# A change to a kernel

A Trainium2 kernel in raw Bass. Each change is traced through the code before it is run; then its result is given, and at the end why.

## The inputs

From the reference program:

~~~python
kernel_name = 'mk_conv_preact_d2_conv_nhwc768_r2_94e408'
~~~

The reference program's inputs, by name, type and shape:

~~~text
x: float32 [4, 32, 32, 384]
L0_conv_in_proj_w: float32 [384, 384]
L0_conv_conv_w: float32 [192, 1, 3, 3]
L0_conv_conv_b: float32 [192]
L0_conv_x_proj_w: float32 [4, 56, 192]
L0_conv_dt_projs_w: float32 [4, 192, 24]
L0_conv_dt_projs_b: float32 [4, 192]
L0_conv_A_logs: float32 [768, 16]
L0_conv_Ds: float32 [768]
L0_conv_out_norm_g: float32 [192]
L0_conv_out_norm_b: float32 [192]
L0_conv_out_proj_w: float32 [384, 192]
L1_conv_w_qkv: float32 [384, 1152]
L1_conv_b_qkv: float32 [1152]
L1_conv_w_proj: float32 [384, 384]
L1_conv_b_proj: float32 [384]
L1_conv_rel_pos_h: float32 [95, 32]
L1_conv_rel_pos_w: float32 [95, 32]
~~~

## The kernel

This version passes the check below. Parts that the changes do not touch are left out, as marked.

~~~python
from contextlib import ExitStack
import concourse.bass as bass
from concourse import mybir
P = 128
B, IMG, C = 4, 32, 384
L = IMG * IMG
CT = C // P
HALF = L // 2
DI, NST, RANK, DIRS = 192, 16, 24, 4
SEQ = DIRS * DI // P
XT = 64
ITEMS = SEQ * NST
NH, HD = 12, 32
HG = P // HD
GROUPS = NH // HG
QB = L // P
STEPS = QB * HG
REL = 2 * IMG - 1
ATT_SCALE = float(HD) ** -0.5
GN_EPS = 1e-5
LN_EPS = 1e-5
SMALL = 2.0 ** -7
DT_AT, EXP_AT, LN_AT, SERIES_AT, SERIES_END_AT, THIRD_AT, PICK_AT, DELTA_AT, DU_AT = 6, 7, 9, 7, 8, 11, 9, 11, 13
C_LAG, ACC_LAG = 3, 5
A_LOG_MAX = 80.0
TILE_ORDER = [0, 3, 1, 4, 2, 5]
F32 = mybir.dt.float32
BF16 = mybir.dt.bfloat16
U8 = mybir.dt.uint8
ALU = mybir.AluOpType
ACT = mybir.ActivationFunctionType
AX_X = mybir.AxisListType.X
KEPT = {
# ... lines 34 to 36 left out
SCAN_MATS = {"w_in": (3 * P, C), "w_xdbl": (3 * P, 2 * P), "w_dt": (P, SEQ * P)}
ATT_MATS = {"w_qkv": (3 * P, 3 * C), "cos": (P, L), "sin": (P, L)}
TAIL_MATS = {"w_out": (2 * P, C), "w_proj": (3 * P, C)}
COLS = {
    "conv_w": 2 * 9, "conv_b": 2, "dt_b": SEQ, "a_log": SEQ * NST, "skip": 2 * DIRS,
    "norm_g": 2, "norm_b": 2, "b_qkv": 9, "b_proj": 3,
}
class Signal:
    def __init__(self, sem, per_image, unit=1):
        self.sem, self.per_image, self.unit = sem, per_image, unit
    def after(self, b, n):
        return n * self.unit
def build(nc, x, mats, cols, sel_in, onehot, out):
    ctx = ExitStack()
    with ctx:
        def sb(name, shape, dt=F32):
            return ctx.enter_context(nc.sbuf_tensor(name, shape, dt))
        def signal(name, per_image, unit=1):
            return Signal(ctx.enter_context(nc.semaphore(name)), per_image, unit)
        X = sb("residual", [P, CT, L])
        XN = sb("normed", [P, CT, L])
        W = {}
        for name, (rows, width) in (KEPT | TAIL_MATS).items():
            W[name] = sb(name, [min(rows, P), max(rows // P, 1), width])
        COL = {name: sb(name, [P, width]) for name, width in COLS.items()}
# ... lines 62 to 77 left out
        arena = sb("arena", [P, M0 * HALF + 34 * L])
        PS = ctx.enter_context(nc.psum_tensor("PS", [P, 8 * HALF], F32))
        def banks(k, n=2):
            return PS[:, k * HALF:(k + n) * HALF]
        PADDED = PS[:, 2 * HALF:2 * HALF + (IMG // 2 + 2) * IMG]
        def place_mats(which, at):
            for name, (rows, width) in which.items():
                k = max(rows // P, 1)
                W[name] = arena[:, at:at + k * width].rearrange("p (k c) -> p k c", k=k)
                at += k * width
            return at
        at = place_mats(SCAN_MATS, 0)
        SEL = arena[0:3 * 2 * NST, at:at + 3 * NST * P // 2].bitcast(BF16).rearrange("p (s c) -> p s c", c=P)
        place_mats(ATT_MATS, 0)
        def from_mats(k, n=1):
            o = M0 * HALF + k * L
            return arena[:, o:o + n * L].rearrange("p (n l) -> p n l", n=n)
        U, YSB, ZS, DTS = from_mats(0, 3), from_mats(3, 3), from_mats(6, 2), from_mats(8)[:, 0, :]
        BCS = from_mats(9, 2).rearrange("p n l -> p (n l)").bitcast(BF16).rearrange("p (g l) -> p g l", g=4)
        DELTA, DU = from_mats(11, 2), from_mats(13, 2)
        SE, SQ3, SR = [from_mats(15 + k)[:, 0, :] for k in range(3)]
        MASK = from_mats(18)[:, 0, 0:L // 4].bitcast(U8)
        R3, R_HC = 3, 4
        HS, DA, BSB, DBU, HC = (from_mats(19, 2), from_mats(21, 3), from_mats(24, R3), from_mats(27, R3),
                                from_mats(30, R_HC))
        CONV = from_mats(19, 2)
        BCP = from_mats(21, 2).rearrange("p n l -> p (n l)").bitcast(BF16)[:, 0:3 * L].rearrange(
            "p (a l) -> p a l", a=3)
        REST = from_mats(23, 2)
        YF, SQ, RSTD = from_mats(11, 2), from_mats(13, 2), from_mats(15)[:, 0, :]
        QX, KX = from_mats(19, HG), from_mats(23, HG)
        V = from_mats(0, 3).rearrange("p n l -> p (n l)").rearrange("p (t c) -> p t c", t=QB)
        OT = from_mats(3, 3)
        PR = from_mats(6, 2)
        QKC = from_mats(8, 3)
        RELC = from_mats(30, 4).rearrange("p (g a) l -> p g a l", g=2)
        PT = from_mats(11, 8).rearrange("p n l -> p (n l)").rearrange("p (s j t q) -> p s j t q", s=2, j=HG, t=QB)
        RAW = [from_mats(k)[:, 0, h * HALF:(h + 1) * HALF] for k in (27, 17) for h in range(2)]
        RT1, RT2 = [from_mats(28 + k)[:, 0, :].rearrange("p (s l) -> p s l", s=2) for k in range(2)]
        OUT = from_mats(27, 3)
        RT = from_mats(10)[:, 0, :]
# ... lines 119 to 121 left out
        a_exp = ctx.enter_context(nc.semaphore("a_exp"))
        image_done = ctx.enter_context(nc.semaphore("image_done"))
        clearing = ctx.enter_context(nc.semaphore("clearing"))
        image_open = ctx.enter_context(nc.semaphore("image_open"))
# ... lines 126 to 130 left out
        out_stored = ctx.enter_context(nc.semaphore("out_stored"))
        conv_input_done = ctx.enter_context(nc.semaphore("conv_input_done"))
# ... lines 133 to 147 left out
        xdbl_psum = signal("xdbl_psum", 2)
        dts_saved = signal("dts_saved", 1)
        bc_hi = signal("bc_hi", 1)
        bc_mid = signal("bc_mid", 1)
        bc_split = signal("bc_split", 1)
        bcs_loaded = signal("bcs_loaded", 12, 16)
        bslot_full = signal("bslot_full", ITEMS + SEQ)
        bslot_free = signal("bslot_free", ITEMS + SEQ)
        cslot_full = signal("cslot_full", ITEMS)
        soft_e = signal("soft_e", SEQ)
        soft_ln = signal("soft_ln", SEQ)
        soft_q = signal("soft_q", SEQ)
        soft_q2 = signal("soft_q2", SEQ)
        soft_q3 = signal("soft_q3", SEQ)
        soft_log = signal("soft_log", SEQ)
        delta_ready = signal("delta_ready", SEQ)
        du_ready = signal("du_ready", SEQ)
        da_ready = signal("da_ready", ITEMS)
        dbu_ready = signal("dbu_ready", ITEMS)
# ... lines 167 to 208 left out
        def steps(eng, sig, b):
            count = [0]
            def link(ins):
                count[0] += 1
                ins.then_inc(sig.sem, 1)
                eng.wait_ge(sig.sem, sig.after(b, count[0]))
            return link
        per_image = range(x_loaded.sem.num, act_step.sem.num + 1)
        def leave_image(eng, b):
            eng.sem_inc(image_done, 1)
            eng.wait_ge(image_open, b + 1)
        PREPARED = [(0, "q"), (0, "k"), (1, "q"), (2, "q"), (1, "k"), (2, "k")]
        PLACE = {(0, "q"): 0, (0, "k"): 1, (1, "q"): 0, (2, "q"): 2, (1, "k"): 1, (2, "k"): 1}
        JOBS = [[(kind, n) for kind in ("proj", "turn", "rel") for n in range(4)],
# ... lines 223 to 226 left out
        START = [(m, ()) for m in range(5)] + [(5, (0,)), (6, ()), (7, (1,)), (8, (2,)), (9, (3,)), (10, (4,)),
                                               (11, (5,)), (None, (6, 7))]
        JOB_AT = [{2 + m * 7 // 5: m for m in range(len(JOBS[1]))}, {6 + 4 * m: m for m in range(len(JOBS[2]))}, {}]
        ROPE_FOR, REL_FOR = [4, 10, 12], [4, 12, 12]
        def job_bank(phase, m):
            return 7 if phase else 4 + m % 4
        def last_use(n):
            return n - 4 if n < 6 else n - 2
        LATE = [("sums", 0), ("norm", 0, 0), ("norm", 1, 0), ("sums", 1), ("norm", 0, 1), ("norm", 1, 1),
                ("next",), None, None, ("sums", 2), ("norm", 2, 0), ("proj", 0, 0), ("proj", 1, 0), ("proj", 2, 0)]
        LATE_AT = {2 * m + 2: job for m, job in enumerate(LATE) if job}
        def norm_count(g, h):
            return 2 * h + g + 1 if g < 2 else 5 + h
        N_COLUMNS = len(COLS) + 1
        LATER = [name for name in KEPT if name != "group_mean"]
        N_CONST = len(LATER) + len(TAIL_MATS)
        block = ctx.enter_context(nc.Block())
        @block.sync
        def _(sp):
            def load_mats(which, sig):
                for name in which:
                    rows = which[name][0]
                    at = W[name][:, :, :] if name in KEPT or name in TAIL_MATS else W[name]
                    sp.dma_start(at, mats[name].rearrange("(k p) c -> p k c", k=max(rows // P, 1))
                                 ).then_inc(sig.sem, 16)
            def load_scan(i, sig):
                sp.dma_start(XN[:, :, :], x[bass.ds(i, 1), :, :].rearrange("o (k p) l -> p (o k) l", p=P)
                             ).then_inc(sig.sem, 16)
                load_mats(SCAN_MATS, sig)
                sp.dma_start(SEL, sel_in).then_inc(sig.sem, 16)
            sp.sem_inc(out_stored, 2 * 16)
            sp.dma_start(XN[:, :, :], x[0:1, :, :].rearrange("o (k p) l -> p (o k) l", p=P)).then_inc(first_x.sem, 16)
            for name in COLS:
                sp.dma_start(COL[name][:, :], cols[name]).then_inc(columns.sem, 16)
            load_mats({"group_mean": KEPT["group_mean"]}, columns)
            load_mats(SCAN_MATS, first_mats)
            sp.dma_start(SEL, sel_in).then_inc(first_mats.sem, 16)
            load_mats({name: KEPT[name] for name in LATER}, consts)
            load_mats(TAIL_MATS, consts)
            with sp.Fori(0, B) as b:
                sp.dma_start(X[:, :, :], x[bass.ds(b, 1), :, :].rearrange("o (k p) l -> p (o k) l", p=P)
                             ).then_inc(x_loaded.sem, 16)
                sp.wait_ge(out_stored, 2 * 16 * (b + 1))
                for part, ready in enumerate((bc_hi, bc_mid, bc_split)):
                    sp.wait_ge(ready.sem, ready.after(b, 1))
                    for g in range(4):
                        sp.dma_start(BCS[32 * part:32 * part + 32, g, :], BCP[32 * g:32 * g + 32, part, :]
                                     ).then_inc(bcs_loaded.sem, 16)
                sp.wait_ge(acc_done.sem, acc_done.after(b, ITEMS))
                load_mats(ATT_MATS, att_loaded)
                for j in range(HG):
                    sp.dma_start(KX[HD:3 * HD, j, :], onehot).then_inc(onehot_loaded.sem, 16)
                def operands(g, j):
                    rows = slice(HD * j, HD * j + HD)
                    return [(QX[0:HD, j, :], QKC[rows, PLACE[g, "q"], :]),
                            (KX[0:HD, j, :], QKC[rows, PLACE[g, "k"], :]),
                            (QX[HD:2 * HD, j, :], RELC[j::HG, g // 2, 0, :]),
                            (QX[2 * HD:3 * HD, j, :], RELC[j::HG, g // 2, 1, :])]
                for k, (ready, count) in enumerate(((rope_ready, 2), (rope_ready, 4), (rel_saved, 2), (rel_saved, 4))):
                    sp.wait_ge(ready.sem, ready.after(b, count))
                    for j in range(HG):
                        dst, src = operands(0, j)[k]
                        sp.dma_start(dst, src).then_inc(head_loaded[j].sem, 16)
                for g in range(1, GROUPS):
                    sp.wait_ge(rope_ready.sem, rope_ready.after(b, ROPE_FOR[g]))
                    sp.wait_ge(rel_saved.sem, rel_saved.after(b, REL_FOR[g]))
                    for j in range(HG):
                        sp.wait_ge(s_psum.sem, s_psum.after(b, STEPS * g - HG + j + 1))
                        for dst, src in operands(g, j):
                            sp.dma_start(dst, src).then_inc(head_loaded[j].sem, 16)
                load_scan((b + 1) % B, next_loaded)
                for h in range(2):
                    sp.wait_ge(pj_read.sem, pj_read.after(b, CT * (h + 1)))
                    at = slice(h * HALF, (h + 1) * HALF)
                    sp.dma_start(out[bass.ds(b, 1), :, at].rearrange("o (k p) l -> p (o k) l", p=P), OUT[:, :, at]
                                 ).then_inc(out_stored, 16)
                sp.wait_ge(image_done, 4 * b + 4)
                sp.sem_inc(clearing, 1)
                sp.sem_clear(per_image)
                sp.sem_inc(image_open, 1)
            sp.wait_ge(out_stored, 2 * 16 * (B + 1))
        @block.tensor
        def _(pe):
            pe.wait_ge(columns.sem, 16 * N_COLUMNS)
            def half_product(dst, h, pairs):
                for k, (lhs, rhs) in enumerate(pairs):
                    last = pe.matmul(dst, lhs, rhs(h), start=(k == 0), stop=(k == len(pairs) - 1))
                return last
            def product(dst, pairs):
                for h in range(2):
                    for k, (lhs, rhs) in enumerate(pairs):
                        last = pe.matmul(dst[:, h * HALF:(h + 1) * HALF], lhs, rhs(h),
                                         start=(k == 0), stop=(k == len(pairs) - 1))
                return last
            def flat(ap):
                return lambda h: ap[:, h * HALF:(h + 1) * HALF]
            def turned(ap):
                return lambda h: ap.rearrange("p (w h) -> p h w", h=IMG)[:, h * (IMG // 2):(h + 1) * (IMG // 2), :]
            def group_stats(ready, done, n, bank):
                pe.wait_ge(ready.sem, n)
                for m in range(CT):
                    near = [k for k in range(CT) if abs(k - m) <= 1]
                    for k in near:
                        last = pe.matmul(PS[:, bank * HALF + 2 * m:bank * HALF + 2 * m + 2],
                                         W["group_mean"][:, k, m * P:(m + 1) * P], mv[:, k, :],
                                         start=(k == near[0]), stop=(k == near[-1]), skip_group_check=True)
                last.then_inc(done.sem, 1)
            group_stats(first_gn[0], first_gn[1], 1, 7)
            pe.wait_ge(xn_first.sem, 1)
            pe.wait_ge(first_mats.sem, first_mats.after(0, len(SCAN_MATS) + 1))
            xn = [flat(XN[:, k, :]) for k in range(CT)]
            def conv_input():
                product(banks(4), [(W["w_in"][:, k, 0:P], xn[k]) for k in range(CT)]).then_inc(conv_input_done, 1)
            conv_input()
            with pe.Fori(0, B) as b:
# ... lines 342 to 352 left out
                def x_proj(which, k):
                    for h in range(2):
                        last = pe.matmul(banks(4 + 2 * which + h, 1), W["w_xdbl"][:, k, which * P:(which + 1) * P],
                                         U[:, k, h * HALF:(h + 1) * HALF], start=(k == 0), stop=(k == 2),
                                         skip_group_check=True)
                    return last
                slot = [0]
                def b_slot():
                    if slot[0]:
                        pe.wait_ge(bslot_free.sem, bslot_free.after(b, slot[0]))
                    slot[0] += 1
                def dt_product(s):
                    b_slot()
                    t = TILE_ORDER[s]
                    product(banks(0), [(W["w_dt"][:, 0, t * P:(t + 1) * P], flat(DTS))]
                            ).then_inc(bslot_full.sem, 1)
                def broadcast(dst, i, c):
                    s, n = divmod(i, NST)
                    t = TILE_ORDER[s]
                    return product(dst, [(SEL[:, (t % 3) * NST + n, :], flat(BCS[0:96, 2 * (t // 3) + c, :]))])
                def c_product(i):
                    if i >= 2:
                        pe.wait_ge(hc_ready.sem, hc_ready.after(b, i - 1))
                    broadcast(banks(2 + 2 * (i % 2)), i, 1).then_inc(cslot_full.sem, 1)
                def accumulate(i):
                    pe.wait_ge(hc_ready.sem, hc_ready.after(b, i + 1))
                    pair, k = divmod(i, 2 * NST)
                    if k == 0 and pair:
                        pe.wait_ge(y_saved.sem, y_saved.after(b, pair))
                    for h in range(2):
                        last = pe.matmul(banks(6)[:, h * HALF:(h + 1) * HALF], W["ident"][:, 0, :],
                                         HC[:, i % R_HC, h * HALF:(h + 1) * HALF],
                                         start=(k == 0), stop=(k == 2 * NST - 1), skip_group_check=True)
                    last.then_inc(acc_done.sem, 1)
# ... lines 387 to 395 left out
                pe.wait_ge(dts_saved.sem, dts_saved.after(b, 1))
                dt_product(0)
                pe.wait_ge(consts.sem, 16 * N_CONST)
                pe.wait_ge(bcs_loaded.sem, bcs_loaded.after(b, 12))
                for i in range(ITEMS):
                    s, n = divmod(i, NST)
                    b_slot()
                    broadcast(banks(0), i, 0).then_inc(bslot_full.sem, 1)
                    if n == DT_AT and s < SEQ - 1:
                        dt_product(s + 1)
                    if i >= C_LAG:
                        c_product(i - C_LAG)
                    if i >= ACC_LAG:
                        accumulate(i - ACC_LAG)
                def bank(k, h):
                    return banks(2 * k + h, 1)
                low, high, idn = W["to_low"][:, 0, :], W["to_high"][:, 0, :], W["ident"][:, 0, :]
                def add_sums(dst, h, lhs, rhs, start=False, stop=False):
                    return pe.matmul(dst, lhs, rhs(h), start=start, stop=stop, skip_group_check=True)
                for i in range(ITEMS, ITEMS + ACC_LAG):
                    if i - C_LAG < ITEMS:
                        c_product(i - C_LAG)
                    accumulate(i - ACC_LAG)
                    if i == ITEMS:
                        pe.wait_ge(bslot_free.sem, bslot_free.after(b, ITEMS + SEQ))
                        for h in range(2):
                            add_sums(bank(0, h), h, idn, flat(YSB[:, 0, :]), start=True)
                    elif i == ITEMS + 1:
                        for h in range(2):
                            add_sums(bank(0, h), h, low, turned(YSB[:, 1, :]))
                    elif i == ITEMS + 2:
                        pe.wait_ge(hc_ready.sem, hc_ready.after(b, ITEMS - 1))
                        for h in range(2):
                            add_sums(bank(1, h)[0:XT, :], h, idn[:, 0:XT], flat(YSB[:, 1, :]), start=True)
# ... lines 430 to 451 left out
                pe.wait_ge(xn_ready.sem, xn_ready.after(b, 1))
                pe.wait_ge(att_loaded.sem, att_loaded.after(b, len(ATT_MATS)))
                def value_product(t, k):
                    if t >= 4 and k == 0:
                        pe.wait_ge(v_saved.sem, v_saved.after(b, t - 3))
                    last = pe.matmul(banks(t % 4, 1)[:, 0:C], XN[:, k, t * P:(t + 1) * P],
                                     W["w_qkv"][:, k, 2 * C:3 * C], start=(k == 0), stop=(k == CT - 1))
                    if k == CT - 1:
                        last.then_inc(v_psum.sem, 1)
# ... lines 461 to 498 left out
                def scores(s):
                    g, k = divmod(s, STEPS)
                    qb, j = divmod(k, HG)
                    if qb == 0:
                        pe.wait_ge(head_loaded[j].sem, head_loaded[j].after(b, 4 * (g + 1)))
                    if s >= 2:
                        pe.wait_ge(exp_done.sem, exp_done.after(b, s - 1))
                    product(banks(2 * (s % 2)), [(QX[0:3 * HD, j, qb * P:(qb + 1) * P], flat(KX[0:3 * HD, j, :]))]
                            ).then_inc(s_psum.sem, 1)
                def turn_probs(s):
                    pe.wait_ge(exp_done.sem, exp_done.after(b, s + 1))
                    if s:
                        pe.wait_ge(pt_saved.sem, pt_saved.after(b, s))
                    for t in range(QB):
                        last = pe.transpose(banks(4)[:, t * P:(t + 1) * P], PR[:, s % 2, t * P:(t + 1) * P], idn)
                    last.then_inc(pt_psum.sem, 1)
                def weigh(n):
                    g = n // QB
                    pe.wait_ge(pt_saved.sem, pt_saved.after(b, HG * (n + 1)))
                    if n:
                        pe.wait_ge(o_saved.sem, o_saved.after(b, n))
                    for t in range(QB):
                        for j in range(HG):
                            head = HG * g + j
                            last = pe.matmul(banks(6, 1)[HD * j:HD * j + HD, (n % 2) * P:(n % 2 + 1) * P],
                                             V[:, t, head * HD:(head + 1) * HD], PT[:, n % 2, j, t, :],
                                             start=(t == 0), stop=(t == QB - 1), skip_group_check=True)
                    last.then_inc(o_psum.sem, 1)
# ... lines 527 to 562 left out
                def project(m, ks):
                    for k in ks:
                        last = pe.matmul(banks(m, 1), W["w_proj"][:, k, m * P:(m + 1) * P], OT[:, k, HALF:L],
                                         start=(k == 0), stop=(k == CT - 1), skip_group_check=True)
                    return last
# ... lines 568 to 602 left out
        def _(dve):
# ... lines 604 to 613 left out
            def half_stats(src, h):
                for k in range(CT):
                    last = dve.bn_stats(bn[:, k, h, :], src[:, k, h * HALF:(h + 1) * HALF])
                return last
            def group_moments(link, stats):
                for k in range(CT):
                    last = dve.bn_aggr(mv[:, k, :], bn[:, k, :, :])
                link(last)
                link(dve.tensor_tensor(g_tmp[:, :], mv[:, :, 0], mv[:, :, 0], ALU.mult))
                dve.tensor_tensor(mv[:, :, 1], mv[:, :, 1], g_tmp[:, :], ALU.add).then_inc(stats.sem, 1)
            def group_variance(link, psum, var, n, bank):
                dve.wait_ge(psum.sem, n)
                link(dve.tensor_copy(gs[:, :, :], PS[:, bank * HALF:bank * HALF + 2 * CT].rearrange(
                    "p (m t) -> p m t", t=2)))
                link(dve.tensor_tensor(g_tmp[:, :], gs[:, :, 0], gs[:, :, 0], ALU.mult))
                link(dve.tensor_tensor(g_tmp[:, :], gs[:, :, 1], g_tmp[:, :], ALU.subtract))
                dve.tensor_scalar(g_tmp[:, :], g_tmp[:, :], GN_EPS, None, ALU.add).then_inc(var.sem, 1)
            def normalise(rstd, n, src, at=slice(0, L)):
                dve.wait_ge(rstd.sem, n)
                for k in range(CT):
                    last = dve.tensor_scalar(XN[:, k, at], src[:, k, at], gs[:, k, 0:1], g_rstd[:, k:k + 1],
                                             ALU.subtract, ALU.mult)
                return last
# ... lines 637 to 642 left out
            with dve.Fori(0, B) as b:
# ... lines 644 to 672 left out
                def soft_series(s):
                    dve.wait_ge(soft_e.sem, soft_e.after(b, s + 1))
                    dve.tensor_scalar(MASK, SE, SMALL, None, ALU.is_lt)
                    dve.scalar_tensor_tensor(out=SQ3, in0=SE, scalar=-1.5, in1=SE, op0=ALU.add,
                                             op1=ALU.mult).then_inc(soft_q2.sem, 1)
                def soft_series_end(s):
                    dve.wait_ge(soft_q2.sem, soft_q2.after(b, s + 1))
                    dve.scalar_tensor_tensor(out=SQ3, in0=SQ3, scalar=3.0, in1=SE, op0=ALU.add,
                                             op1=ALU.mult).then_inc(soft_q.sem, 1)
                def soft_pick(s):
                    dve.wait_ge(soft_ln.sem, soft_ln.after(b, s + 1))
                    dve.wait_ge(soft_q3.sem, soft_q3.after(b, s + 1))
                    dve.copy_predicated(DELTA[:, s % 2, :], MASK, SQ3).then_inc(soft_log.sem, 1)
                def scan(i):
                    s = i // NST
                    dve.wait_ge(da_ready.sem, da_ready.after(b, i + 1))
                    dve.wait_ge(dbu_ready.sem, dbu_ready.after(b, i + 1))
                    if i >= 2:
                        dve.wait_ge(hc_ready.sem, hc_ready.after(b, i - 1))
                    step = 1 if TILE_ORDER[s] < 3 else -1
                    dve.tensor_tensor_scan(HS[:, i % 2, ::step], DA[:, i % 3, ::step], DBU[:, i % R3, ::step],
                                           0.0, ALU.mult, ALU.add).then_inc(scan_done.sem, 1)
                def times_c(i):
                    dve.wait_ge(scan_done.sem, scan_done.after(b, i + 1))
                    dve.wait_ge(cslot_full.sem, cslot_full.after(b, i + 1))
                    if i >= R_HC:
                        dve.wait_ge(acc_done.sem, acc_done.after(b, i - R_HC + 1))
                    dve.tensor_tensor(HC[:, i % R_HC, :], HS[:, i % 2, :], banks(2 + 2 * (i % 2)), ALU.mult
                                      ).then_inc(hc_ready.sem, 1)
# ... lines 702 to 706 left out
                dve.wait_ge(soft_log.sem, soft_log.after(b, 1))
                dve.tensor_tensor(DELTA[:, 0, :], DELTA[:, 0, :], SR, ALU.add).then_inc(delta_ready.sem, 1)
                dve.wait_ge(delta_ready.sem, delta_ready.after(b, 1))
                dve.tensor_tensor(DU[:, 0, :], DELTA[:, 0, :], U[:, TILE_ORDER[0] % 3, :], ALU.mult
                                  ).then_inc(du_ready.sem, 1)
                dve.wait_ge(du_ready.sem, du_ready.after(b, 1))
                dve.wait_ge(bslot_free.sem, bslot_free.after(b, 1 + dt_before(0)))
                dve.tensor_tensor(DBU[:, 0, :], DU[:, 0, :], BSB[:, 0, :], ALU.mult).then_inc(dbu_ready.sem, 1)
                for i in range(ITEMS):
                    s, n = divmod(i, NST)
                    scan(i)
                    if i:
                        times_c(i - 1)
# ... lines 720 to 726 left out
                def half(h):
                    return slice(h * HALF, (h + 1) * HALF)
                def bank(k, h):
                    return banks(2 * k + h, 1)
# ... lines 731 to 803 left out
                def save_turned(s):
                    n = s // HG
                    dve.wait_ge(pt_psum.sem, pt_psum.after(b, s + 1))
                    if n >= 2:
                        dve.wait_ge(o_psum.sem, o_psum.after(b, n - 1))
                    dve.tensor_copy(PT[:, n % 2, s % HG, :, :], banks(4).rearrange("p (t q) -> p t q", t=QB)
                                    ).then_inc(pt_saved.sem, 1)
# ... lines 811 to 834 left out
                def invert_sums(which):
                    last_step = (2 * STEPS, 2 * STEPS + STEPS // 2, 3 * STEPS)[which]
                    rows = row_sum[:, :, 0:2 * HG] if which == 0 else \
                        row_sum[:, (which - 1) * QB // 2:which * QB // 2, 2 * HG:3 * HG]
                    dve.wait_ge(exp_done.sem, exp_done.after(b, last_step))
                    dve.reciprocal(rows, rows).then_inc(rs_ready.sem, 1)
# ... lines 841 to 873 left out
        def _(act):
# ... lines 875 to 885 left out
            with act.Fori(0, B) as b:
                link = steps(act, act_step, b)
                def by_column(ap):
                    return ap.rearrange("p (h w) -> p w h", h=IMG)
                def grid(ap):
                    return ap.rearrange("p (w h) -> p w h", h=IMG)
                for m, src in ((0, banks(4)), (1, PADDED[:, IMG:(IMG // 2 + 1) * IMG])):
# ... lines 893 to 901 left out
                act.activation(ZS[:, 0, :], banks(0), ACT.Silu)
                act.activation(ZS[0:XT, 1, :], banks(6)[0:XT, :], ACT.Silu).then_inc(z_read.sem, 1)
                act.activation(grid(U[XT:P, 1, :]), by_column(CONV[0:XT, 0, :]), ACT.Silu)
                act.activation(grid(U[0:XT, 2, :]), by_column(CONV[XT:P, 0, :]), ACT.Silu)
# ... lines 906 to 909 left out
                    last = act.activation(grid(U[XT:P, 2, :])[:, :, h * (IMG // 2):(h + 1) * (IMG // 2)],
                                          src.rearrange("p (h w) -> p w h", w=IMG), ACT.Silu)
                last.then_inc(u_ready.sem, 1)
                act.preload_act_table_set("natural_log_exp_and_others")
                act.wait_ge(xdbl_psum.sem, xdbl_psum.after(b, 1))
                act.activation(DTS, banks(4), ACT.Copy).then_inc(dts_saved.sem, 1)
                slot = [0]
                def soft(s):
                    t = TILE_ORDER[s]
                    slot[0] += 1
                    act.wait_ge(bslot_full.sem, bslot_full.after(b, slot[0]))
                    bias = COL["dt_b"][:, t:t + 1]
                    if s:
                        act.wait_ge(delta_ready.sem, delta_ready.after(b, s))
                    link(act.activation(SE, banks(0), ACT.Abs, bias=bias))
                    act.activation(SR, banks(0), ACT.Relu, bias=bias).then_inc(bslot_free.sem, 1)
                def soft_exp(s):
                    act.activation(SE, SE, ACT.Exp, scale=-1.0).then_inc(soft_e.sem, 1)
                def soft_log1p(s):
                    act.wait_ge(soft_e.sem, soft_e.after(b, s + 1))
                    act.activation(DELTA[:, s % 2, :], SE, ACT.Ln, bias=one[:, 0:1]).then_inc(soft_ln.sem, 1)
                def soft_third(s):
                    act.wait_ge(soft_q.sem, soft_q.after(b, s + 1))
                    act.activation(SQ3, SQ3, ACT.Copy, scale=1.0 / 3.0).then_inc(soft_q3.sem, 1)
                def decay(i):
                    s, n = divmod(i, NST)
                    if n == 0:
                        act.wait_ge(delta_ready.sem, delta_ready.after(b, s + 1))
                    if i >= 3:
                        act.wait_ge(scan_done.sem, scan_done.after(b, i - 2))
                    at = TILE_ORDER[s] * NST + n
                    act.activation(DA[:, i % 3, :], DELTA[:, s % 2, :], ACT.Exp, bias=a_inf[:, at:at + 1],
                                   scale=a_neg[:, at:at + 1]).then_inc(da_ready.sem, 1)
                act.wait_ge(xdbl_psum.sem, xdbl_psum.after(b, 2))
                act.activation(BCP[:, 0, :], banks(6), ACT.Copy).then_inc(bc_hi.sem, 1)
                soft(0)
                soft_exp(0)
                soft_log1p(0)
                for i in range(ITEMS):
                    s, n = divmod(i, NST)
                    slot[0] += 1
                    act.wait_ge(bslot_full.sem, bslot_full.after(b, slot[0]))
                    if i >= R3:
                        act.wait_ge(dbu_ready.sem, dbu_ready.after(b, i - R3 + 1))
                    act.activation(BSB[:, i % R3, :], banks(0), ACT.Copy).then_inc(bslot_free.sem, 1)
                    decay(i)
                    if n == DT_AT and s < SEQ - 1:
                        soft(s + 1)
                    if n == EXP_AT and s < SEQ - 1:
                        soft_exp(s + 1)
                    if n == LN_AT and s < SEQ - 1:
# ... lines 961 to 964 left out
                    if (k == ACC_LAG - 1 and pair) or i == ITEMS - 1:
                        done = pair if i != ITEMS - 1 else pair + 1
                        act.wait_ge(acc_done.sem, acc_done.after(b, 2 * NST * done))
                        act.activation(YSB[:, done - 1, :], banks(6), ACT.Copy).then_inc(y_saved.sem, 1)
                def half(h):
                    return slice(h * HALF, (h + 1) * HALF)
                for h in range(2):
                    act.wait_ge(yc_ready.sem, yc_ready.after(b, h + 1))
                    act.activation(SQ[:, 0, half(h)], YF[:, 0, half(h)], ACT.Square)
                    act.activation(SQ[0:XT, 1, half(h)], YF[0:XT, 1, half(h)], ACT.Square).then_inc(sq_ready.sem, 1)
                for h in range(2):
                    act.wait_ge(var_psum.sem, var_psum.after(b, h + 1))
                    link(act.activation(RSTD[:, half(h)], banks(6 + h, 1), ACT.Ln, bias=eps[:, 0:1]))
                    act.activation(RSTD[:, half(h)], RSTD[:, half(h)], ACT.Exp, scale=-0.5).then_inc(rstd_ready.sem, 1)
                def group_rstd(n):
                    act.wait_ge(gn_var.sem, gn_var.after(b, n))
                    link(act.activation(g_rstd[:, :], g_tmp[:, :], ACT.Ln))
                    act.activation(g_rstd[:, :], g_rstd[:, :], ACT.Exp, scale=-0.5).then_inc(gn_rstd.sem, 1)
                group_rstd(1)
                def save_v(t):
                    act.wait_ge(v_psum.sem, v_psum.after(b, t + 1))
                    act.activation(V[:, t, :], banks(t % 4, 1)[:, 0:C], ACT.Copy).then_inc(v_saved.sem, 1)
                def job(phase, m):
                    kind, n = JOBS[phase][m]
                    if kind != "proj":
                        return
                    act.wait_ge(proj_psum.sem, proj_psum.after(b, n + 1))
                    if n >= 4:
                        act.wait_ge(turn_psum.sem, turn_psum.after(b, last_use(n) + 1))
                        act.wait_ge(cos_done.sem, cos_done.after(b, last_use(n) + 1))
                    g, side = PREPARED[n // 2]
                    bias = COL["b_qkv"][:, g:g + 1] if side == "q" else bk_scaled[:, g:g + 1]
                    act.activation(RAW[n if n < 4 else n % 2], banks(job_bank(phase, m), 1), ACT.Identity, bias=bias,
                                   scale=1.0 if side == "q" else ATT_SCALE).then_inc(raw_saved.sem, 1)
                def save_turned(s):
                    n = s // HG
                    act.wait_ge(pt_psum.sem, pt_psum.after(b, s + 1))
                    if n >= 2:
                        act.wait_ge(o_psum.sem, o_psum.after(b, n - 1))
                    act.activation(PT[:, n % 2, s % HG, :, :], banks(4).rearrange("p (t q) -> p t q", t=QB),
                                   ACT.Copy).then_inc(pt_saved.sem, 1)
                def save_sums(n):
                    g, qb = divmod(n, QB)
                    act.wait_ge(o_psum.sem, o_psum.after(b, n + 1))
                    act.activation(OT[:, g, qb * P:(qb + 1) * P], banks(6, 1)[:, (n % 2) * P:(n % 2 + 1) * P],
                                   ACT.Copy).then_inc(o_saved.sem, 1)
# ... lines 1011 to 1036 left out
        def _(pool):
            with pool.Fori(0, B) as b:
                def delta(s):
                    pool.wait_ge(soft_log.sem, soft_log.after(b, s + 1))
                    pool.tensor_tensor(DELTA[:, s % 2, :], DELTA[:, s % 2, :], SR, ALU.add
                                       ).then_inc(delta_ready.sem, 1)
                def times_u(s):
                    pool.wait_ge(delta_ready.sem, delta_ready.after(b, s + 1))
                    pool.tensor_tensor(DU[:, s % 2, :], DELTA[:, s % 2, :], U[:, TILE_ORDER[s] % 3, :], ALU.mult
                                       ).then_inc(du_ready.sem, 1)
                pool.wait_ge(dbu_ready.sem, dbu_ready.after(b, 1))
                for i in range(1, ITEMS):
                    s, n = divmod(i, NST)
                    if n == 0:
                        pool.wait_ge(du_ready.sem, du_ready.after(b, s + 1))
                    pool.wait_ge(bslot_free.sem, bslot_free.after(b, i + 1 + dt_before(i)))
                    if i >= R3:
                        pool.wait_ge(scan_done.sem, scan_done.after(b, i - R3 + 1))
                    pool.tensor_tensor(DBU[:, i % R3, :], DU[:, s % 2, :], BSB[:, i % R3, :], ALU.mult
                                       ).then_inc(dbu_ready.sem, 1)
                    if s < SEQ - 1 and n == DELTA_AT:
                        delta(s + 1)
                    if s < SEQ - 1 and n == DU_AT:
                        times_u(s + 1)
                pool.wait_ge(att_loaded.sem, att_loaded.after(b, len(ATT_MATS)))
                for n in range(2 * len(PREPARED)):
                    tensor, h = divmod(n, 2)
                    at = slice(h * HALF, (h + 1) * HALF)
                    pool.wait_ge(raw_saved.sem, raw_saved.after(b, n + 1))
                    pool.tensor_tensor(RT1[:, h, :], RAW[n if n < 4 else n % 2], W["cos"][:, 0, at], ALU.mult
                                       ).then_inc(cos_done.sem, 1)
                    pool.wait_ge(cos_done.sem, cos_done.after(b, n + 1))
                    pool.wait_ge(sin_done.sem, sin_done.after(b, n + 1))
                    if n in (4, 10):
                        for loaded in head_loaded:
                            pool.wait_ge(loaded.sem, loaded.after(b, 4 if n == 4 else 8))
                    pool.tensor_tensor(QKC[:, PLACE[PREPARED[tensor]], at], RT1[:, h, :], RT2[:, h, :], ALU.add
                                       ).then_inc(rope_ready.sem, 1)
                leave_image(pool, b)
def dt_before(i):
    s, n = divmod(i, NST)
    return 1 + s + (1 if n > DT_AT and s < SEQ - 1 else 0)
def kernel(x, L0_conv_in_proj_w, L0_conv_conv_w, L0_conv_conv_b, L0_conv_x_proj_w, L0_conv_dt_projs_w,
           L0_conv_dt_projs_b, L0_conv_A_logs, L0_conv_Ds, L0_conv_out_norm_g, L0_conv_out_norm_b,
           L0_conv_out_proj_w, L1_conv_w_qkv, L1_conv_b_qkv, L1_conv_w_proj, L1_conv_b_proj,
           L1_conv_rel_pos_h, L1_conv_rel_pos_w):
    import ml_dtypes
    import numpy as np
# ... lines 1085 to 1087 left out
    def halves(v, twice=False):
        v = np.asarray(v)
        o = np.zeros((P, 2) + v.shape[1:], f)
        o[:, 0] = v[:P]
        o[:XT, 1] = v[P:]
        if twice:
            o[XT:, 1] = v[P:]
        return o
    def tiles(v):
        return np.ascontiguousarray(np.asarray(v).reshape(-1, P).T)
    mats, cols = {}, {}
# ... lines 1099 to 1102 left out
        order = k % 2
# ... lines 1104 to 1122 left out
    rows = (np.arange(P) % HD) // 2
# ... lines 1124 to 1141 left out
        mats[name] = rel.reshape(P, HG * REL)
# ... lines 1143 to 1158 left out
    onehot = np.zeros((2 * IMG, L), f)
# ... lines 1160 to 1164 left out
    def given(name, a, dtype=f):
        a = np.ascontiguousarray(a, dtype)
        arrays[name] = a
        return nc.dram_tensor(name, a.shape, mybir.dt.from_np(a.dtype), kind="ExternalInput").ap()
    x_ap = given("x_in", xt)
    mat_aps = {k: given(k + "_in", v) for k, v in mats.items()}
    col_aps = {k: given(k + "_in", v) for k, v in cols.items()}
    sel_ap = given("sel_in", sel, ml_dtypes.bfloat16)
    onehot_ap = given("onehot_in", onehot)
    out_ap = nc.dram_tensor("out_t", (B, C, L), F32, kind="ExternalOutput").ap()
    build(nc, x_ap, mat_aps, col_aps, sel_ap, onehot_ap, out_ap)
    r = run_bass_kernel_spmd(nc, [arrays], core_ids=[0])
    got = np.asarray(r.results[0]["out_t"])
    return np.ascontiguousarray(got.transpose(0, 2, 1)).reshape(B, IMG, IMG, C)
~~~

## The check

Each version is built for the chip and then run in the instruction-level simulator with its race detector on. The run must end, and the outputs must be finite and agree with the reference within bounds. A version can fail by a data race, a semaphore race, a deadlock, NaN or inf, wrong values, a read of memory that it has not written, or a refusal by the build. The simulator fills memory that was never written with NaN and refuses most reads of bytes that still belong to an earlier tile.

## Change 1, to the kernel above

~~~diff
--- before.py
+++ after.py
@@ -22,6 +22,7 @@
 SMALL = 2.0 ** -7
 DT_AT, EXP_AT, LN_AT, SERIES_AT, SERIES_END_AT, THIRD_AT, PICK_AT, DELTA_AT, DU_AT = 6, 7, 9, 7, 8, 11, 9, 11, 13
 C_LAG, ACC_LAG = 3, 5
+R3 = 3
 A_LOG_MAX = 80.0
 TILE_ORDER = [0, 3, 1, 4, 2, 5]
 F32 = mybir.dt.float32
@@ -46,7 +47,7 @@
         self.sem, self.per_image, self.unit = sem, per_image, unit
     def after(self, b, n):
         return n * self.unit
-def build(nc, x, mats, cols, sel_in, onehot, out):
+def build(nc, x, mats, cols, sel_in, onehot, b_rows, out):
     ctx = ExitStack()
     with ctx:
         def sb(name, shape, dt=F32):
@@ -97,10 +98,11 @@
         DELTA, DU = from_mats(11, 2), from_mats(13, 2)
         SE, SQ3, SR = [from_mats(15 + k)[:, 0, :] for k in range(3)]
         MASK = from_mats(18)[:, 0, 0:L // 4].bitcast(U8)
-        R3, R_HC = 3, 4
+        R_HC = 4
         HS, DA, BSB, DBU, HC = (from_mats(19, 2), from_mats(21, 3), from_mats(24, R3), from_mats(27, R3),
                                 from_mats(30, R_HC))
         CONV = from_mats(19, 2)
+        BROWS = from_mats(20)[:, 0, :]
         BCP = from_mats(21, 2).rearrange("p n l -> p (n l)").bitcast(BF16)[:, 0:3 * L].rearrange(
             "p (a l) -> p a l", a=3)
         REST = from_mats(23, 2)
@@ -151,8 +153,11 @@
         bc_mid = signal("bc_mid", 1)
         bc_split = signal("bc_split", 1)
         bcs_loaded = signal("bcs_loaded", 12, 16)
-        bslot_full = signal("bslot_full", ITEMS + SEQ)
-        bslot_free = signal("bslot_free", ITEMS + SEQ)
+        b_saved = signal("b_saved", 1)
+        b_stored = signal("b_stored", 2, 16)
+        b_loaded = [signal(f"b_loaded_{r}", 2 * SEQ * NST, 16) for r in range(R3)]
+        dt_full = signal("dt_full", SEQ)
+        dt_free = signal("dt_free", SEQ)
         cslot_full = signal("cslot_full", ITEMS)
         soft_e = signal("soft_e", SEQ)
         soft_ln = signal("soft_ln", SEQ)
@@ -267,11 +272,24 @@
                 sp.dma_start(X[:, :, :], x[bass.ds(b, 1), :, :].rearrange("o (k p) l -> p (o k) l", p=P)
                              ).then_inc(x_loaded.sem, 16)
                 sp.wait_ge(out_stored, 2 * 16 * (b + 1))
+                sp.wait_ge(b_saved.sem, b_saved.after(b, 1))
+                for g in range(2):
+                    sp.dma_start(b_rows[32 * g:32 * g + 32, :], BROWS[64 * g:64 * g + 32, :]).then_inc(b_stored.sem, 16)
                 for part, ready in enumerate((bc_hi, bc_mid, bc_split)):
                     sp.wait_ge(ready.sem, ready.after(b, 1))
                     for g in range(4):
                         sp.dma_start(BCS[32 * part:32 * part + 32, g, :], BCP[32 * g:32 * g + 32, part, :]
                                      ).then_inc(bcs_loaded.sem, 16)
+                sp.wait_ge(b_stored.sem, b_stored.after(b, 2))
+                for i in range(ITEMS):
+                    t, n = TILE_ORDER[i // NST], i % NST
+                    if i >= R3:
+                        sp.wait_ge(dbu_ready.sem, dbu_ready.after(b, i - R3 + 1))
+                    for rows, order in b_parts(t):
+                        row = 32 * (t // 3) + NST * order + n
+                        sp.dma_start(BSB[rows, i % R3, :],
+                                     b_rows[row:row + 1, :].to_broadcast([rows.stop - rows.start, L])
+                                     ).then_inc(b_loaded[i % R3].sem, 16)
                 sp.wait_ge(acc_done.sem, acc_done.after(b, ITEMS))
                 load_mats(ATT_MATS, att_loaded)
                 for j in range(HG):
@@ -356,16 +374,12 @@
                                          U[:, k, h * HALF:(h + 1) * HALF], start=(k == 0), stop=(k == 2),
                                          skip_group_check=True)
                     return last
-                slot = [0]
-                def b_slot():
-                    if slot[0]:
-                        pe.wait_ge(bslot_free.sem, bslot_free.after(b, slot[0]))
-                    slot[0] += 1
                 def dt_product(s):
-                    b_slot()
+                    if s:
+                        pe.wait_ge(dt_free.sem, dt_free.after(b, s))
                     t = TILE_ORDER[s]
                     product(banks(0), [(W["w_dt"][:, 0, t * P:(t + 1) * P], flat(DTS))]
-                            ).then_inc(bslot_full.sem, 1)
+                            ).then_inc(dt_full.sem, 1)
                 def broadcast(dst, i, c):
                     s, n = divmod(i, NST)
                     t = TILE_ORDER[s]
@@ -399,9 +413,7 @@
                 pe.wait_ge(bcs_loaded.sem, bcs_loaded.after(b, 12))
                 for i in range(ITEMS):
                     s, n = divmod(i, NST)
-                    b_slot()
-                    broadcast(banks(0), i, 0).then_inc(bslot_full.sem, 1)
-                    if n == DT_AT and s < SEQ - 1:
+                    if n == DT_AT - 2 and s < SEQ - 1:
                         dt_product(s + 1)
                     if i >= C_LAG:
                         c_product(i - C_LAG)
@@ -417,7 +429,7 @@
                         c_product(i - C_LAG)
                     accumulate(i - ACC_LAG)
                     if i == ITEMS:
-                        pe.wait_ge(bslot_free.sem, bslot_free.after(b, ITEMS + SEQ))
+                        pe.wait_ge(dt_free.sem, dt_free.after(b, SEQ))
                         for h in range(2):
                             add_sums(bank(0, h), h, idn, flat(YSB[:, 0, :]), start=True)
                     elif i == ITEMS + 1:
@@ -710,7 +722,7 @@
                 dve.tensor_tensor(DU[:, 0, :], DELTA[:, 0, :], U[:, TILE_ORDER[0] % 3, :], ALU.mult
                                   ).then_inc(du_ready.sem, 1)
                 dve.wait_ge(du_ready.sem, du_ready.after(b, 1))
-                dve.wait_ge(bslot_free.sem, bslot_free.after(b, 1 + dt_before(0)))
+                dve.wait_ge(b_loaded[0].sem, b_loaded[0].after(b, b_count(0)))
                 dve.tensor_tensor(DBU[:, 0, :], DU[:, 0, :], BSB[:, 0, :], ALU.mult).then_inc(dbu_ready.sem, 1)
                 for i in range(ITEMS):
                     s, n = divmod(i, NST)
@@ -913,16 +925,14 @@
                 act.preload_act_table_set("natural_log_exp_and_others")
                 act.wait_ge(xdbl_psum.sem, xdbl_psum.after(b, 1))
                 act.activation(DTS, banks(4), ACT.Copy).then_inc(dts_saved.sem, 1)
-                slot = [0]
                 def soft(s):
                     t = TILE_ORDER[s]
-                    slot[0] += 1
-                    act.wait_ge(bslot_full.sem, bslot_full.after(b, slot[0]))
+                    act.wait_ge(dt_full.sem, dt_full.after(b, s + 1))
                     bias = COL["dt_b"][:, t:t + 1]
                     if s:
                         act.wait_ge(delta_ready.sem, delta_ready.after(b, s))
                     link(act.activation(SE, banks(0), ACT.Abs, bias=bias))
-                    act.activation(SR, banks(0), ACT.Relu, bias=bias).then_inc(bslot_free.sem, 1)
+                    act.activation(SR, banks(0), ACT.Relu, bias=bias).then_inc(dt_free.sem, 1)
                 def soft_exp(s):
                     act.activation(SE, SE, ACT.Exp, scale=-1.0).then_inc(soft_e.sem, 1)
                 def soft_log1p(s):
@@ -933,6 +943,8 @@
                     act.activation(SQ3, SQ3, ACT.Copy, scale=1.0 / 3.0).then_inc(soft_q3.sem, 1)
                 def decay(i):
                     s, n = divmod(i, NST)
+                    if i == 0:
+                        act.wait_ge(bcs_loaded.sem, bcs_loaded.after(b, 12))
                     if n == 0:
                         act.wait_ge(delta_ready.sem, delta_ready.after(b, s + 1))
                     if i >= 3:
@@ -941,17 +953,13 @@
                     act.activation(DA[:, i % 3, :], DELTA[:, s % 2, :], ACT.Exp, bias=a_inf[:, at:at + 1],
                                    scale=a_neg[:, at:at + 1]).then_inc(da_ready.sem, 1)
                 act.wait_ge(xdbl_psum.sem, xdbl_psum.after(b, 2))
+                act.activation(BROWS, banks(6), ACT.Copy).then_inc(b_saved.sem, 1)
                 act.activation(BCP[:, 0, :], banks(6), ACT.Copy).then_inc(bc_hi.sem, 1)
                 soft(0)
                 soft_exp(0)
                 soft_log1p(0)
                 for i in range(ITEMS):
                     s, n = divmod(i, NST)
-                    slot[0] += 1
-                    act.wait_ge(bslot_full.sem, bslot_full.after(b, slot[0]))
-                    if i >= R3:
-                        act.wait_ge(dbu_ready.sem, dbu_ready.after(b, i - R3 + 1))
-                    act.activation(BSB[:, i % R3, :], banks(0), ACT.Copy).then_inc(bslot_free.sem, 1)
                     decay(i)
                     if n == DT_AT and s < SEQ - 1:
                         soft(s + 1)
@@ -1049,7 +1057,7 @@
                     s, n = divmod(i, NST)
                     if n == 0:
                         pool.wait_ge(du_ready.sem, du_ready.after(b, s + 1))
-                    pool.wait_ge(bslot_free.sem, bslot_free.after(b, i + 1 + dt_before(i)))
+                    pool.wait_ge(b_loaded[i % R3].sem, b_loaded[i % R3].after(b, b_count(i)))
                     if i >= R3:
                         pool.wait_ge(scan_done.sem, scan_done.after(b, i - R3 + 1))
                     pool.tensor_tensor(DBU[:, i % R3, :], DU[:, s % 2, :], BSB[:, i % R3, :], ALU.mult
@@ -1073,9 +1081,12 @@
                     pool.tensor_tensor(QKC[:, PLACE[PREPARED[tensor]], at], RT1[:, h, :], RT2[:, h, :], ALU.add
                                        ).then_inc(rope_ready.sem, 1)
                 leave_image(pool, b)
-def dt_before(i):
-    s, n = divmod(i, NST)
-    return 1 + s + (1 if n > DT_AT and s < SEQ - 1 else 0)
+def b_parts(t):
+    if t % 3 == 1:
+        return [(slice(0, XT), 0), (slice(XT, P), 1)]
+    return [(slice(0, P), 0 if t % 3 == 0 else 1)]
+def b_count(i):
+    return sum(len(b_parts(TILE_ORDER[k // NST])) for k in range(i % R3, i + 1, R3))
 def kernel(x, L0_conv_in_proj_w, L0_conv_conv_w, L0_conv_conv_b, L0_conv_x_proj_w, L0_conv_dt_projs_w,
            L0_conv_dt_projs_b, L0_conv_A_logs, L0_conv_Ds, L0_conv_out_norm_g, L0_conv_out_norm_b,
            L0_conv_out_proj_w, L1_conv_w_qkv, L1_conv_b_qkv, L1_conv_w_proj, L1_conv_b_proj,
@@ -1172,7 +1183,8 @@
     sel_ap = given("sel_in", sel, ml_dtypes.bfloat16)
     onehot_ap = given("onehot_in", onehot)
     out_ap = nc.dram_tensor("out_t", (B, C, L), F32, kind="ExternalOutput").ap()
-    build(nc, x_ap, mat_aps, col_aps, sel_ap, onehot_ap, out_ap)
+    b_rows = nc.dram_tensor("b_rows", (4 * NST, L), F32, kind="Internal").ap()
+    build(nc, x_ap, mat_aps, col_aps, sel_ap, onehot_ap, b_rows, out_ap)
     r = run_bass_kernel_spmd(nc, [arrays], core_ids=[0])
     got = np.asarray(r.results[0]["out_t"])
     return np.ascontiguousarray(got.transpose(0, 2, 1)).reshape(B, IMG, IMG, C)
~~~

### Trace

1. Hunks in order.
- `R3` becomes a module constant; `build` takes `b_rows`.
- `BROWS = from_mats(20)` is a new alias in the arena.
- `bslot_full/free` go; `b_saved`, `b_stored`, three `b_loaded`, `dt_full`, `dt_free` come.
- SP stores BROWS to DRAM `b_rows`, then loads each item's B row, broadcast, into `BSB[:, i % 3]`.
- PE: no B broadcast; `dt_product(s+1)` at n == 4; final wait on `dt_free`.
- DVE and Pool wait on `b_loaded`.
- ACT: `soft` uses `dt_full/dt_free`, `decay(0)` waits for `bcs_loaded`, a BROWS copy is added, the BSB copy goes.
- `b_parts` and `b_count` replace `dt_before`; `b_rows` is an Internal fp32 tensor of 64 x 1024.

2. Which rows are stored? `broadcast` reads `BCS[.., 2*(t//3)+c]`, and BCS group g comes from BCP rows 32g..32g+31, itself a copy of `banks(6)`. B has c = 0, so groups 0 and 2: rows 0-31 and 64-95. The store takes `BROWS[64*g:64*g+32]` for g = 0, 1, the same rows, into b_rows 0-31 and 32-63. `row = 32*(t//3) + 16*order + n` peaks at 32+16+15 = 63, in bounds.

3. Does `b_parts` match the tile layout? DI = 192 and tiles are 128 rows. Tile 0 is direction 0's first 128; tile 1 is direction 0's last 64, then direction 1's first 64; tile 2 is the rest. The code agrees: `U[XT:P, 1]` and `U[0:XT, 2]` are filled from the two halves of `CONV[.., 0, :]`. `b_parts(1)` gives 0:64 order 0 and 64:128 order 1. The row order inside each 32 is set by left-out host lines (`order = k % 2` is printed); it fits 16 rows per order. Reverse tiles use the same L index with `::step`, so they need no change. Fp32 rows replace a three-way bf16 split, with no precision loss.

4. Slot 20 is also `CONV[:, 1]` and `HS[:, 1]`. Can the BROWS write hit a CONV read? ACT waits `xdbl_psum` 2 first. Those products need the finished U, which ACT signals through `u_ready` after its printed CONV reads; the PE wait itself is in left-out lines. BCP occupies 21 and half of 22, disjoint. On the other side, `scan(1)` writes slot 20 while the store might read it. Scan(1) needs `dbu_ready` 2, hence `b_loaded`, whose DMAs SP issued after `b_stored` reached 2*16. Both stores have then landed.

5. BSB slots 24-26: BSB[0] overlaps `REST[:, 1]`. SP passes `bc_split` before its first BSB load. That split is left-out code, but its name and place as third part make it the last product of REST. DA[0..1] overlap BCP, which the BCS DMAs read. The removed BSB wait used to imply they were over; now `decay(0)` waits `bcs_loaded` 12 itself, and its 192 count is all twelve DMAs. DA[2] = slot 23 = REST[0] is covered by the same wait, since the last four of those DMAs follow `bc_split`.

6. Ring of three. Item 0 loads slot 0, `b_loaded[0]` = 16, DVE waits `b_count(0)` = 1 → 16. Item 3 needs `dbu_ready` >= 1, so DVE has read slot 0. Item 32 (s = 2, t = 1) has two DMAs on `b_loaded[2]`: predecessors 2, 5, ..., 29 are 10 loads, so `b_count(32)` = 12, wait 192, reachable only with both in. Item 35 issues after `dbu_ready` 33. The Trainium skill's DMA page warns about two in-flight DMAs sharing a semaphore, where an intermediate count says nothing; here the wait is for the full sum, and later DMAs are not issued until it was met. Item 95 (slot 2): 10+11*2+11 = 43 loads, matching items 2..29, 32..62 and 65..95; wait 688. Nothing printed limits such a value.

7. DRAM ordering: SP waits `b_stored` 2 before any read of `b_rows`. In the next image the stores follow `image_done`, and Pool or DVE waited for every load before leaving. Source broadcast in a DMA is allowed by the DMA page ("a source may repeat"); destinations name each element once.

8. Banks 0-1 now hold only dt products. `dt_product(s)` for s >= 1 waits `dt_free` s, meaning both the linked Abs and the Relu of `soft(s-1)` have read. The tail sums at i == ITEMS wait `dt_free` 6, the last soft. Is `YSB[:, 0]` still ordered there, since `bslot_free` 102 used to follow its save? `accumulate(32)` and `accumulate(64)` wait `y_saved` 1 and 2, so YSB 0 and 1 are known to PE.

9. PE may now run ahead of ACT. `c_product(0)` at i = 3 writes banks 2-3 and `c_product(1)` banks 4-5. PE passed `dts_saved` (banks 4-5 read) and `bcs_loaded`, behind `bc_hi` and the DVE split, with PADDED read earlier. Later ones wait `hc_ready`. `accumulate(0)` writes banks 6-7 after `hc_ready` 1; ACT's BROWS read precedes `bc_hi` on the FIFO and `b_saved` was waited by SP. The DVE reads of bank 6 end by `bc_split`.

10. ACT lost `dbu_ready` i-2. `soft_log1p(s+1)` at item 16s+9 rewrites the DELTA slot that Pool's `times_u(s-1)` read. `decay(16s+9)` waited `scan_done` 16s+7, needing DBU of item 16s+6, and Pool issued that after `du_ready` s+1. Closed. SR and SE are guarded by the kept `delta_ready` wait. Pool's DBU overwrite keeps `scan_done`. DBU[0] = slot 27 against the previous OUT store: SP waited `out_stored` before the loads that release DVE.

11. Deadlock? At s = 0: PE i = 4 issues `dt_product(1)`, waiting `dt_free` 1 from `soft(0)`, issued before the loop. ACT item 6 needs `dt_full` 2; before that `decay(6)` needs scan(3), which needs HC(1), which needs `c_product(1)`, issued at PE i = 4 after the dt product. All advance. At item 36 ACT waits `acc_done` 32; PE i = 36 accumulates item 31, needing scan(32) and decay(32), already issued. SP's loop waits only on `dbu_ready` 1..93, fed by loads already issued. ACT's BROWS copy needs nothing from SP in this image beyond what `bc_hi` needed.

12. Clears: the new signals sit between `bc_split` and `cslot_full`, inside the `per_image` range. Their final increments are waited for: `b_saved` and `b_stored` by SP, `b_loaded` by Pool, `dt_full` by ACT, `dt_free` by PE, before SP's `image_done` wait. Five semaphores net are added; the full count is in left-out lines. SBUF does not grow. BROWS is an ACT read of PSUM and fp32 write to SBUF, legal; DMAs touch SBUF and DRAM only.

13. Forecast: no fault found. The riskiest access is BROWS in slot 20 under `HS[:, 1]`, closed by `sp.wait_ge(b_stored.sem, b_stored.after(b, 2))` ahead of every `b_loaded` DMA; next is DA over BCP, closed by the `bcs_loaded` wait in `decay`. Remaining doubt lies in the left-out split and the host row order. The version should pass.

Verdict before the run: it passes the check (chance of passing: 88 in 100).

### Result

The version passed the check. It also gave the right result on a Trainium2 chip.

## Why change 1 passed

A near version failed with a data race:

~~~text
RaceCondition: Single-core race (core 0)
WRITE(arena) without proper synchronization with prior op READ(arena) that updates bcs_loaded to 16, but this WRITE only waited on bcs_loaded >= 0. The prior op is SDMA packets on HWDGE queue of SP (qSPDynamicHW) engines 0,1,2,3,4,5,6,7,8,9,10,11,12,13,14,15 (#28 on engine 0).
Prior Instruction I-97 :  SP DMACopy wait:S[bc_hi]>=1 out=[dt.bfloat16@arena_set+30720:[[81920, 32], [1, 1024]]] in=[dt.bfloat16@arena_set+55296:[[81920, 32], [1, 1024]]] queue=qSPDynamicHW mode=Copy oob_is_err=True cce_op=AluOpType.bypass single_packet=False ant_dge_precooked=False  update:S[bcs_loaded]+=16
[cut]
~~~

From that version to this one:

~~~diff
--- before.py
+++ after.py
@@ -103,5 +103,5 @@
                                 from_mats(30, R_HC))
         CONV = from_mats(19, 2)
-        BROWS = from_mats(29)[:, 0, :]
+        BROWS = from_mats(20)[:, 0, :]
         BCP = from_mats(21, 2).rearrange("p n l -> p (n l)").bitcast(BF16)[:, 0:3 * L].rearrange(
             "p (a l) -> p a l", a=3)
@@ -944,4 +944,6 @@
                 def decay(i):
                     s, n = divmod(i, NST)
+                    if i == 0:
+                        act.wait_ge(bcs_loaded.sem, bcs_loaded.after(b, 12))
                     if n == 0:
                         act.wait_ge(delta_ready.sem, delta_ready.after(b, s + 1))
~~~

The removed ACT wait on `bslot_full` before the `BSB` copy did a second job. PE had passed `pe.wait_ge(bcs_loaded.sem, bcs_loaded.after(b, 12))` before its first broadcast, so ACT could not reach `decay(0)` while the BCS DMAs were still reading BCP. DA and BCP both start at `from_mats(21)`. Without that wait, `decay(0)` has only `delta_ready` 1, and its chain starts at `dt_product(0)`, which PE issues before its own `bcs_loaded` wait.

The near version lacks `act.wait_ge(bcs_loaded.sem, bcs_loaded.after(b, 12))`. Its message reports a WRITE that waited on `bcs_loaded >= 0` against I-97, an SP DMA reading arena bf16 offset 55296. That is fp32 offset 27648. I-97's output at 30720 is fp32 15360, the start of BCS at slot 9, so slot 21 is 15360 + 12 x 1024 = 27648: the start of BCP and of `DA[:, 0, :]`. The writer is not named in the printed part, but the only wait that the repair adds stands in `decay(0)`, whose activation writes that slot. The other changed line moves BROWS from slot 29 to slot 20; neither overlaps slot 21, so it does not touch this fault.

The rule comes from the message and the code: an engine's overwrite must be ordered after the completion of the DMA that reads the bytes. All twelve DMAs give 192, which the added line requires. The Trainium skill's DMA page likewise lets only the full count prove completion.

The trace in hindsight. The forecast was right. Step 5 decided it: it names the overlap of DA and BCP, the removed wait that used to cover it, and the new wait in `decay(0)`. Step 13 ranks this access second, behind BROWS, but gives its correct closing line. Recounted and correct: 192 for the BCS loads, 12 loads at item 32, 43 loads and 688 on slot 2, `dbu_ready` up to 93, five semaphores net.

Step 5 inferred the `bc_split` order from its "name and place as third part". Steps 3, 4 and 12 also leaned on left-out lines: the host row order, PE's `u_ready` wait and the semaphore total. The pass settles these doubts for the simulator, and the reported chip run gave the right result.

To carry over. When a copy or broadcast through a ring is replaced by DMA, list what its removed semaphore wait also ordered. Where a later write on that engine reuses an aliased buffer that DMAs still read, check that the engine is ordered after their completion, for example by its own wait for their full count or through another engine that has waited for it.
